# Reordering the per-window linear steps (output projection, MLP input turn, V projection, next attention input) and gating the shared normalised-row buffer in the host-side scheduler

A Trainium2 kernel in Tile, reviewed for correctness before it was run.

## The reference

~~~python
import numpy as np
import jax
import jax.numpy as jnp
def _softmax(x, axis=-1):
    return jax.nn.softmax(x, axis=axis)
def _gelu(x):
    return jax.nn.gelu(x, approximate=True)
def _silu(x):
    return jax.nn.silu(x)
def _sigmoid(x):
    return jax.nn.sigmoid(x)
def _layernorm(x, axis=-1, eps=1e-05):
    m = jnp.mean(x, axis=axis, keepdims=True)
    v = jnp.var(x, axis=axis, keepdims=True)
    return (x - m) / jnp.sqrt(v + eps)
def _scatter_add(tgt, idx, src, axis=0):
    return tgt.at[idx].add(src)
def _segment_sum(src, seg, n):
    return jax.ops.segment_sum(src, seg, n)
kernel_name = 'mk_cond_seq_d1_seqx_r2_4bd396'
def setup_inputs(seed: int=0):
    np.random.seed(seed)
    _w = jnp.asarray
    def _rec_inputs():
        import jax
        import jax.numpy as jnp
        _rk = jax.random.key(seed)
        x = -0.0002928 + 1 * jax.random.normal(jax.random.fold_in(_rk, 1), (8, 1024, 512), jnp.float32)
        _lenS = 1024 - jax.random.randint(jax.random.fold_in(_rk, 7), (8,), 0, max(1, 1024 // 4) + 1, jnp.int32)
        _lenS2 = 1024 - jax.random.randint(jax.random.fold_in(_rk, 8), (8,), 0, max(1, 1024 // 4) + 1, jnp.int32)
        cond_1024 = 0.0061147 + 1.02565 * jax.random.normal(jax.random.fold_in(_rk, 11), (8, 512), jnp.float32)
        return (x, cond_1024)
    x, cond_1024 = _rec_inputs()
    def _L0_cond_setup():
        import jax, jax.numpy as jnp
        import numpy as np
        D = 512
        H = 16
        HD = 4 * D
        B, T = (4, 512)
        EPS = 1e-05
        def _layernorm(x, g, b):
            mu = jnp.mean(x, axis=-1, keepdims=True)
            var = jnp.mean(jnp.square(x - mu), axis=-1, keepdims=True)
            return (x - mu) * jax.lax.rsqrt(var + EPS) * g + b
        def _attention(x, Wqkv, Wproj, bproj):
            b, t, c = x.shape
            hd = c // H
            qkv = (x @ Wqkv).reshape(b, t, 3, H, hd).transpose(2, 0, 3, 1, 4)
            q, k, v = (qkv[0], qkv[1], qkv[2])
            scale = hd ** (-0.5)
            scores = jnp.einsum('bhqd,bhkd->bhqk', q, k) * scale
            causal = jnp.tril(jnp.ones((t, t), bool))
            scores = jnp.where(causal, scores, -jnp.inf)
            attn = jax.nn.softmax(scores, axis=-1)
            out = jnp.einsum('bhqk,bhkd->bhqd', attn, v)
            out = out.transpose(0, 2, 1, 3).reshape(b, t, c)
            return out @ Wproj + bproj
        key = jax.random.key(seed)
        ks = jax.random.split(key, 12)
        s = 0.02
        return {'x': jax.random.normal(ks[0], (B, T, D), jnp.float32), 'condition': jax.random.normal(ks[1], (B, D), jnp.float32), 'Wqkv': jax.random.normal(ks[2], (D, 3 * D), jnp.float32) * s, 'Wproj': jax.random.normal(ks[3], (D, D), jnp.float32) * s, 'bproj': jnp.zeros((D,), jnp.float32), 'W1': jax.random.normal(ks[4], (D, HD), jnp.float32) * s, 'b1': jnp.zeros((HD,), jnp.float32), 'W2': jax.random.normal(ks[5], (HD, D), jnp.float32) * s, 'b2': jnp.zeros((D,), jnp.float32), 'g1': jnp.ones((D,), jnp.float32), 'be1': jnp.zeros((D,), jnp.float32), 'g2': jnp.ones((D,), jnp.float32), 'be2': jnp.zeros((D,), jnp.float32), 'Wada': jax.random.normal(ks[6], (D, 6 * D), jnp.float32) * s, 'bada': jax.random.normal(ks[7], (6 * D,), jnp.float32) * s}
    _L0_cond_all = _L0_cond_setup()
    _L0_cond_in = {k: v for k, v in _L0_cond_all.items() if k in ('Wqkv', 'Wproj', 'bproj', 'W1', 'b1', 'W2', 'b2', 'g1', 'be1', 'g2', 'be2', 'Wada', 'bada')}
    del _L0_cond_all
    return {'x': x, 'cond_1024': cond_1024, 'L0_cond_Wqkv': _L0_cond_in['Wqkv'], 'L0_cond_Wproj': _L0_cond_in['Wproj'], 'L0_cond_bproj': _L0_cond_in['bproj'], 'L0_cond_W1': _L0_cond_in['W1'], 'L0_cond_b1': _L0_cond_in['b1'], 'L0_cond_W2': _L0_cond_in['W2'], 'L0_cond_b2': _L0_cond_in['b2'], 'L0_cond_g1': _L0_cond_in['g1'], 'L0_cond_be1': _L0_cond_in['be1'], 'L0_cond_g2': _L0_cond_in['g2'], 'L0_cond_be2': _L0_cond_in['be2'], 'L0_cond_Wada': _L0_cond_in['Wada'], 'L0_cond_bada': _L0_cond_in['bada']}
def reference(x, cond_1024, L0_cond_Wqkv, L0_cond_Wproj, L0_cond_bproj, L0_cond_W1, L0_cond_b1, L0_cond_W2, L0_cond_b2, L0_cond_g1, L0_cond_be1, L0_cond_g2, L0_cond_be2, L0_cond_Wada, L0_cond_bada):
    import jax
    import jax.numpy as jnp
    def _L0_cond_ref(x, condition, Wqkv, Wproj, bproj, W1, b1, W2, b2, g1, be1, g2, be2, Wada, bada):
        import jax, jax.numpy as jnp
        import numpy as np
        D = 512
        H = 16
        HD = 4 * D
        B, T = (4, 512)
        EPS = 1e-05
        def _layernorm(x, g, b):
            mu = jnp.mean(x, axis=-1, keepdims=True)
            var = jnp.mean(jnp.square(x - mu), axis=-1, keepdims=True)
            return (x - mu) * jax.lax.rsqrt(var + EPS) * g + b
        def _attention(x, Wqkv, Wproj, bproj):
            b, t, c = x.shape
            hd = c // H
            qkv = (x @ Wqkv).reshape(b, t, 3, H, hd).transpose(2, 0, 3, 1, 4)
            q, k, v = (qkv[0], qkv[1], qkv[2])
            scale = hd ** (-0.5)
            scores = jnp.einsum('bhqd,bhkd->bhqk', q, k) * scale
            causal = jnp.tril(jnp.ones((t, t), bool))
            scores = jnp.where(causal, scores, -jnp.inf)
            attn = jax.nn.softmax(scores, axis=-1)
            out = jnp.einsum('bhqk,bhkd->bhqd', attn, v)
            out = out.transpose(0, 2, 1, 3).reshape(b, t, c)
            return out @ Wproj + bproj
        mod = jax.nn.silu(condition) @ Wada + bada
        sh_a, sc_a, gt_a, sh_m, sc_m, gt_m = jnp.split(mod, 6, axis=1)
        xn = _layernorm(x, g1, be1)
        xm = xn * (1.0 + sc_a[:, None, :]) + sh_a[:, None, :]
        x = x + gt_a[:, None, :] * _attention(xm, Wqkv, Wproj, bproj)
        xn = _layernorm(x, g2, be2)
        xm = xn * (1.0 + sc_m[:, None, :]) + sh_m[:, None, :]
        h = jax.nn.gelu(xm @ W1 + b1, approximate=False)
        x = x + gt_m[:, None, :] * (h @ W2 + b2)
        return x
    x = _L0_cond_ref(x, cond_1024, L0_cond_Wqkv, L0_cond_Wproj, L0_cond_bproj, L0_cond_W1, L0_cond_b1, L0_cond_W2, L0_cond_b2, L0_cond_g1, L0_cond_be1, L0_cond_g2, L0_cond_be2, L0_cond_Wada, L0_cond_bada)
    return x
_drawn_inputs = setup_inputs
def setup_inputs(seed=0):
    import zlib
    import numpy as np
    out = dict(_drawn_inputs(seed))
    spreads = {'L0_cond_bproj': (0.0, 0.281),
     'L0_cond_b1': (0.0, 0.533),
     'L0_cond_b2': (0.0, 0.32),
     'L0_cond_g1': (1.0, 0.6),
     'L0_cond_be1': (0.0, 0.8),
     'L0_cond_g2': (1.0, 0.6),
     'L0_cond_be2': (0.0, 0.8)}
    factors = {'L0_cond_Wqkv': 3.113, 'L0_cond_Wproj': 3.082, 'L0_cond_bada': 8.0}
    for name, (base, spread) in spreads.items():
        noise = np.random.default_rng([zlib.crc32(name.encode()), seed]).standard_normal(out[name].shape)
        drawn = base * np.exp(spread * noise) if base else spread * noise
        out[name] = jnp.asarray(drawn.astype(out[name].dtype))
    for name, factor in factors.items():
        out[name] = (out[name] * factor).astype(out[name].dtype)
    return out
~~~

## The kernel before

This version passed the check below.

Parts that the change does not touch are left out, as marked.

~~~python
from contextlib import ExitStack
import concourse.bass as bass
import concourse.tile as tile
from concourse import mybir
from concourse.bass import ts
from concourse.masks import make_causal_mask, make_identity
from concourse._compat import with_exitstack
F32 = mybir.dt.float32
BF16 = mybir.dt.bfloat16
AF = mybir.ActivationFunctionType
ALU = mybir.AluOpType
AX = mybir.AxisListType
PSUM = bass.MemoryType.PSUM
H = 16
EPS = 1e-5
MASKED = -1e30
@with_exitstack
def kernel_body(
    ctx: ExitStack,
    tc: tile.TileContext,
    x: bass.AP,
    cond: bass.AP,
# ... lines 23 to 36 left out
):
    nc = tc.nc
    B, T, D = x.shape
    HD = W1.shape[1]
    P = 128
    hd = D // H
    scale = float(hd) ** -0.5
    TB = 512
    NTT = TB // P
    NHALF = T // TB
    NC = D // P
    NF = HD // P
    HPG = P // hd
    NMOD = 6 * NC
    NQ = HD // D
    HB = D // 2
    RING = 8
    const = ctx.enter_context(tc.tile_pool(name="const", bufs=1))
    wp = ctx.enter_context(tc.tile_pool(name="wp", bufs=RING))
    kvp = ctx.enter_context(tc.tile_pool(name="kvp", bufs=3))
    act = ctx.enter_context(tc.tile_pool(name="act", bufs=2))
    xrp = ctx.enter_context(tc.tile_pool(name="xrp", bufs=2))
    pp = ctx.enter_context(tc.tile_pool(name="pp", bufs=1))
    rowp = ctx.enter_context(tc.tile_pool(name="rowp", bufs=1))
    tmp = ctx.enter_context(tc.tile_pool(name="tmp", bufs=2))
    small = ctx.enter_context(tc.tile_pool(name="small", bufs=2))
    kept = ctx.enter_context(tc.tile_pool(name="kept", bufs=1, space=bass.MemoryType.DRAM))
    ps_st = ctx.enter_context(tc.tile_pool(name="ps_st", bufs=1, space=PSUM))
    ps_po = ctx.enter_context(tc.tile_pool(name="ps_po", bufs=1, space=PSUM))
    ps_l = ctx.enter_context(tc.tile_pool(name="ps_l", bufs=1, space=PSUM))
    ctx.enter_context(tc.manual_schedule())
    blocks = [(b, h) for b in range(B) for h in range(NHALF)]
    NB = len(blocks)
# ... lines 70 to 73 left out
    NEVER = float("inf")
    SYNC, PIPE, SWITCH, TABLE = 100, 250, 150, 1283
    COLUMN = 0.84
# ... lines 77 to 85 left out
    def note(engine, ns, reads=(), writes=(), port=False):
# ... lines 87 to 91 left out
        if engine == "POOL":
            pool_spans.append((start, end))
            del pool_spans[:-16]
        for k in reads:
# ... lines 96 to 108 left out
    def note_act(ns, func, reads=(), writes=()):
        if func is not None and table[0] != func:
            table[0] = func
            ns += TABLE
# ... lines 113 to 129 left out
    banks = [ps_l.tile([P, TB], F32, tag=f"l{i}", name=f"bank_{i}") for i in range(3)]
    live = [False] * len(banks)
    BANK = "a bank"
    def bank_at():
        free = [left.get(("l", i), 0.0) for i in range(3) if not live[i]]
        return min(free, default=NEVER)
    def lin_bank():
        i = min(
            (i for i in range(3) if not live[i]),
            key=lambda i: left.get(("l", i), 0.0),
        )
        live[i] = True
# ... lines 142 to 166 left out
    MM = 853
    TR = 108
# ... lines 169 to 181 left out
        + [("sums", "v", 0), ("at", 1), ("v", 0)],
        0: [("load_xa", 2), ("preps",), ("k", 1), ("norm_a", 2), ("gates", "a"), ("q", 1)]
        + [("mod", 3), ("at", 2), ("v", 1), ("load_xr", 0), ("mod", 4), ("columns_m",), ("gates", "m")],
    }
    late = []
    for w in range(1, NB):
        n = w - 1
        m = mlp_steps(n)
        even = blocks[n][1] == 0
        rows_a = [("rows", blocks[n][0], "a")] if even else []
        rows_m = [("rows", blocks[n][0], "m")] if even else []
        own = m[:1] + ([("load_xa", w + 2)] if w + 2 < NB else []) + m[1:3]
        own += [("norm_a", w + 2)] if w + 2 < NB else []
        if w == NB - 1:
            steps = late[:1] + rows_a + [("proj", n), ("mt", n)] + late[1:]
            steps += [("v", w)] + rows_m + own + m[3:5] + [("load_xr", w)] + m[5:6]
            late = m[6:]
        else:
            steps = late + [("v", w)] + rows_a + [("proj", n), ("mt", n), ("k", w + 1)]
            if w == 2:
                steps = late + [("v", w), ("k", w + 1)] + rows_a + [("proj", n), ("mt", n)]
            if w == 1:
                steps = rows_a + [("k", w + 1), ("proj", n), ("mt", n)]
            steps += [("q", w + 1)] + rows_m + own
            at = [("at", w + 2)] if w + 2 < NB else []
            if blocks[w][1] == 0:
                steps += m[3:5] + [("load_xr", w)]
                late = m[5:6] + at + m[6:]
            else:
                steps += m[3:5] + [("load_xr", w)] + m[5:6] + at
                late = m[6:]
        plan[w] = steps
    n = NB - 1
    plan[NB] = [late[0], ("beside", late[1]), ("proj", n), ("mt", n)] + mlp_steps(n)
    kept_sums = {}
    column_source = {"k": (Wqkv, 1), "q": (Wqkv, 0), "v": (Wqkv, 2)}
    def source_of(step):
        kind = step[0]
        if kind == "u":
            return W1, step[-1]
        return column_source[kind]
    ORDER = ("A11", "A12", "S2", "S1", "S3", "S4", "A22")
    DOWN_ORDER = (("A11", "S1"), ("S4", "A12"), ("S2",), ("S3", "A22"))
    AT = {"A11": (0, 0), "A12": (1, 0), "A22": (1, 1)}
    FULL = {"A11": (0, 0), "A12": (1, 0), "A21": (0, 1), "A22": (1, 1)}
    RAW = ((0, 0), (1, 0), (0, 1), (1, 1))
    GATES = {"a": (2, bproj), "m": (5, b2)}
    def raw_step(step):
        return step[0] in ("k", "q", "v") and step[1] == 0
    def pieces_of(step):
        kind = step[0]
# ... lines 233 to 236 left out
        if kind == "beside":
            return pieces_of(step[1])
        if kind == "proj":
            return [(Wproj, 0, k) for k in range(NC)]
        if kind == "d":
# ... lines 242 to 254 left out
    order = [at for w in range(-1, NB + 1) for step in plan[w] for at in pieces_of(step)]
    costs = {"at": 16 * TR, "mt": 16 * TR, "gates": 4 * MM, "mod": 32 * TR}
    costs.update({kind: 16 * MM for kind in ("proj",)})
    costs.update({kind: 14 * MM for kind in ("k", "q", "v", "u")})
    def planned_time(w):
# ... lines 260 to 262 left out
    def fetch():
        while len(ring) < len(order) and (len(ring) < RING or len(ring) - RING in used):
            i = len(ring)
            at = order[i]
            is_sum = isinstance(at[2], str)
            if is_sum and (id(at[0]), *at[1:]) not in kept_sums:
                return
            w = wp.tile([P, D], F32, tag="w", name=f"w_{i}")
# ... lines 271 to 274 left out
            else:
                nc.sync.dma_start(w, rows_of(*at))
            ring.append(w)
    def take(count):
        i = taken[0]
# ... lines 280 to 290 left out
    cond_sb = tmp.tile([P, TB], F32, tag="y", name="cond_sb")[:B, :]
    nc.sync.dma_start(cond_sb, cond)
    vecs = [(g1, NC), (be1, NC), (g2, NC), (be2, NC), (bproj, NC), (b2, NC), (b1, NF), (bada, NMOD)]
    n_rows = sum(n for _, n in vecs)
    rows = tmp.tile([P, TB], F32, tag="y", name="rows")[:n_rows, :P]
    at, r0 = [], 0
    for v, n in vecs:
        nc.scalar.dma_start(rows[r0 : r0 + n, :], v.rearrange("(c p) -> c p", p=P))
        at.append(r0)
        r0 += n
    O_G1, O_BE1, O_G2, O_BE2, O_BPROJ, O_B2, O_B1, O_BADA = at
    by_pe = {f"m{n}" for n in range(NB)} | {"a0", "a1"}
    Q = P // NTT
    def hat_tile(key):
        return tmp.tile([P, NTT, D], F32, tag="hat", name=f"hat_{key}", bufs=1)
    def load_x(n):
        b, h = blocks[n]
        rows = hat_tile(f"a{n}")
        for t in range(NTT):
            some = x[b, h * TB + t * P : h * TB + (t + 1) * P, :]
            if f"a{n}" in by_pe:
                nc.sync.dma_start(rows[:, t, :], some)
            else:
                nc.sync.dma_start(rows[ts(t, Q), :, :], some.rearrange("(t i) d -> i t d", i=Q))
        return rows
    x_pre = {0: load_x(0)}
    fetch()
    ident = const.tile([P, P], F32, tag="ident", name="ident")
    make_identity(nc, ident)
    mask = const.tile([P, P], F32, tag="mask", name="mask")
    make_causal_mask(nc, mask, MASKED)
    eps = const.tile([P, 1], F32, tag="eps", name="eps")
    nc.gpsimd.memset(eps, EPS)
    ones = const.tile([P, hd], F32, tag="ones", name="ones")
    nc.gpsimd.memset(ones, 1.0)
    minus_half = const.tile([P, NTT], F32, tag="minus_half", name="minus_half")
    nc.gpsimd.memset(minus_half, -0.5)
    minus_ones = const.tile([P, P], BF16, tag="minus_ones", name="minus_ones")
    nc.gpsimd.memset(minus_ones, -1.0)
    mcols = const.tile([P, NTT, P], BF16, tag="mcols", name="mcols")
    nc.gpsimd.memset(mcols, 0.0)
    ident_b = const.tile([P, P], BF16, tag="ident_b", name="ident_b")
    nc.vector.tensor_copy(ident_b, ident)
    cond_act = tmp.tile([P, TB], F32, tag="top", name="cond_act", bufs=1)[:B, :]
    nc.scalar.activation(cond_act, cond_sb, AF.Silu)
    warm = const.tile([P, 1], F32, tag="warm", name="warm")
# ... lines 337 to 341 left out
    condT = const.tile([P, NC, B], F32, tag="condT", name="condT")
# ... lines 343 to 345 left out
    cols = const.tile([P, n_rows], F32, tag="cols", name="cols")
    nc.vector.tensor_copy(cols, pcols)
    modT = const.tile([P, NMOD, B], F32, tag="modT", name="modT")
# ... lines 349 to 374 left out
    def norm_columns(name, shift_at, gain_at, o_g, o_b):
        gain = const.tile([P, NC, B], F32, tag=f"gain{name}", name=f"gain{name}")
        shift = const.tile([P, NC, B], F32, tag=f"shift{name}", name=f"shift{name}")
        one_plus = small.tile([P, NC, B], F32, tag="onep", name=f"onep{name}")
# ... lines 379 to 386 left out
    def gates(kind):
# ... lines 388 to 393 left out
        b_gate = tmp.tile([P, D], F32, tag="y", name=f"b_gate_{kind}")[:B, :]
        b_out = tmp.tile([P, D], F32, tag="y", name=f"b_out_{kind}")[:B, :]
# ... lines 396 to 413 left out
        for name, row in ((f"g{kind}", b_gate), (f"gb{kind}", b_out)):
            kept_rows[name] = kept.tile([B, D], F32, tag=f"kept_{name}", name=f"kept_{name}")
            nc.sync.dma_start(kept_rows[name], row)
    def gate_broadcasts(b, kind):
        name = f"g{kind}"
        row = rowp.tile([P, D], F32, tag=f"row{name}", name=f"row_{name}_{b}")
        nc.sync.dma_start(row, kept_rows[name][b : b + 1, :].to_broadcast([P, D]))
        gate_rows[name] = row
    def bias_row(n, kind):
        b = blocks[n][0]
        row = rowp.tile([P, D], F32, tag="rowgb", name=f"row_gb{kind}_{n}")
# ... lines 425 to 431 left out
    def run_jobs(everything=False):
        while jobs and (
            everything or (now["DVE"] <= now["PE"] and due(jobs[0][1]) <= now["PE"])
        ):
            jobs.pop(0)[0]()
    act_jobs = []
    def run_act_jobs(everything=False):
        while act_jobs and (
            everything or (min(now["ACT"], now["DVE"]) <= now["PE"] and due(act_jobs[0][1]) <= now["PE"])
        ):
            act_jobs.pop(0)[0]()
    pool_jobs = []
    def run_pool_jobs(everything=False):
        while pool_jobs and (
            everything or (now["POOL"] <= now["PE"] and due(pool_jobs[0][1]) <= now["PE"])
        ):
            pool_jobs.pop(0)[0]()
# ... lines 449 to 452 left out
            job()
        else:
            excursions.insert(0 if first else len(excursions), (job, reads))
    def run_excursions(limit=None):
        n = len(excursions) if limit is None else min(limit, len(excursions))
        for _ in range(n):
            excursions.pop(0)[0]()
    def hurry():
        while jobs and due(jobs[0][1]) <= now["PE"] + 500:
            jobs.pop(0)[0]()
        while act_jobs and due(act_jobs[0][1]) <= now["PE"] + 500:
            act_jobs.pop(0)[0]()
        while excursions and due(excursions[0][1]) <= now["PE"] + 500:
            excursions.pop(0)[0]()
    hats = {}
    def normalize(tiles, key, sources):
        for t in range(NTT):
            written["hat", key, t] = NEVER
        mv = small.tile([P, NTT, 2], F32, tag="mv", name=f"mv_{key}")
        rstd = small.tile([P, NTT], F32, tag="rstd", name=f"rstd_{key}")
        offset = small.tile([P, NTT], F32, tag="offset", name=f"offset_{key}")
        def statistics(t):
            st = small.tile([P, nc.vector.BN_STATS_DIM], F32, tag="st", name=f"st_{key}_{t}")
            nc.vector.bn_stats(st, tiles[:, t, :])
            nc.vector.bn_aggr(mv[:, t, :], st)
            note("DVE", 850, [sources[t]], [("mv", key)])
            if t < NTT - 1:
                return
            if alone[0]:
                root()
                for i in range(NTT):
                    apply_tile(i)
                return
            power()
            for i in range(NTT):
                act_jobs.append((lambda i=i: apply_tile(i), [("rstd", key)]))
        def root():
            nc.scalar.activation(rstd, mv[:, :, 1], AF.Sqrt, bias=eps)
            note_act(300, "sqrt", [("mv", key)], [("rstd", key)])
            nc.vector.reciprocal(rstd, rstd)
            nc.vector.scalar_tensor_tensor(offset, mv[:, :, 0], -1.0, rstd, ALU.mult, ALU.mult)
            note("DVE", 360, [("rstd", key)], [("rstd", key)], port=True)
        def power():
            nc.gpsimd.tensor_scalar(rstd, mv[:, :, 1], EPS, None, ALU.add)
            nc.gpsimd.tensor_tensor(rstd, rstd, minus_half, ALU.pow)
            nc.gpsimd.tensor_scalar(offset, mv[:, :, 0], -1.0, None, ALU.mult)
            nc.gpsimd.tensor_tensor(offset, offset, rstd, ALU.mult)
            note("POOL", 1500, [("mv", key)], [("rstd", key)])
        to = [None]
        def apply_tile(t):
            if t == 0:
                hats[key] = to[0] = hat_tile(key) if key[0] == "m" else tiles
            xh, xt = to[0][:, t, :], tiles[:, t, :]
            reads, writes = [("rstd", key)], [("hat", key, t)]
            if (key == "a0" and t % 2) if alone[0] else sooner(reads, writes, 700, 800) == "DVE":
                nc.vector.tensor_scalar(
                    xh, xt, rstd[:, t : t + 1], offset[:, t : t + 1], ALU.mult, ALU.add
                )
                note("DVE", 700, reads, writes, port=True)
            else:
                nc.scalar.activation(
                    xh, xt, AF.Identity, bias=offset[:, t : t + 1], scale=rstd[:, t : t + 1]
                )
                note_act(800, None, reads, writes)
        for t in range(NTT):
            add_job(lambda t=t: statistics(t), [sources[t]], key[0] == "m")
    def normalize_tile(xt, key, t, source):
        mv = small.tile([P, 2], F32, tag="mv1", name=f"mv_{key}_{t}")
        rstd = small.tile([P, 1], F32, tag="rstd1", name=f"rstd_{key}_{t}")
        offset = small.tile([P, 1], F32, tag="offset1", name=f"offset_{key}_{t}")
        st = small.tile([P, nc.vector.BN_STATS_DIM], F32, tag="st", name=f"st_{key}_{t}")
        nc.vector.bn_stats(st, xt)
        nc.vector.bn_aggr(mv, st)
        note("DVE", 850, [source], [("mv", key, t)])
        nc.scalar.activation(rstd, mv[:, 1:2], AF.Sqrt, bias=eps)
        note_act(300, "sqrt", [("mv", key, t)], [("rstd", key, t)])
        written["hat", key, t] = NEVER
        def apply():
            nc.vector.reciprocal(rstd, rstd)
            nc.vector.scalar_tensor_tensor(offset, mv[:, 0:1], -1.0, rstd, ALU.mult, ALU.mult)
            note("DVE", 360, [("rstd", key, t)], [("rstd", key, t)], port=True)
            if t == 0:
                hats[key] = hat_tile(key)
            nc.scalar.activation(hats[key][:, t, :], xt, AF.Identity, bias=offset, scale=rstd)
            note_act(800, None, [("rstd", key, t)], [("hat", key, t)])
        return apply
    def turn(key, rows, xm):
        small_blocks = xm.rearrange("p c n -> p (c n)")
        by_tile = small_blocks.rearrange("p (m h t i) -> p h m t i", m=NTT, h=NC, t=NTT)
        written["blocks", key] = NEVER
        def turn_tile(t):
            into = by_tile[:, :, :, t, :]
            nc.vector.transpose(into, rows[:, t, :].rearrange("p (h m i) -> p h m i", m=NTT, i=Q))
            done = [("blocks", key)] if t == NTT - 1 else []
            note("DVE", 620, [("hat", key, t)], done)
        for t in range(NTT):
            add_job(lambda t=t: turn_tile(t), [("hat", key, t)], key[0] == "m")
        yield [("blocks", key)], []
        held = kept.tile([P, NTT * D], F32, tag=f"held_{turns[0] % 2}", name=f"held_{key}")
# ... lines 552 to 560 left out
    HOLDING = 8000
    turns = [0]
    def modulated(key, gain, shift, b, guards):
        for t in ("B11", "B21", "B22", "T1", "T2", "T3", "T4"):
            written[key, t] = NEVER
        turned = key not in by_pe
        if turned:
            yield [*(("hat", key, t) for t in range(NTT)), *guards], []
        else:
            yield [("hat", key, 0), *guards], [BANK]
        got = hats.pop(key)
        xm = act.tile([P, NC, TB], F32, tag="xm", name=f"xm_{key}")
        sums = act.tile([P, 3, 2, HB], F32, tag="t", name=f"t_{key}")
# ... lines 574 to 588 left out
        for c in range(NC):
# ... lines 590 to 597 left out
            else:
                if c:
                    yield [("hat", key, 0)], [BANK]
                bank = lin_bank()
                source, out, values = ("l", bank), xm[:, c, :], banks[bank]
                for t in range(NTT):
                    if t:
                        yield [("hat", key, t)], []
                    nc.tensor.transpose(banks[bank][:, ts(t, P)], got[:, t, ts(c, P)], ident)
                    note_pe(TR, "whole", [("hat", key, t)], [("l", bank)])
            writes = [at["B11"], at["T1"]] if c < 2 else [at["B21"], at["B22"]]
            if sooner([source], writes, 770, 780) == "DVE":
                nc.vector.tensor_scalar(
                    out, values, gain[:, c, b : b + 1], shift[:, c, b : b + 1],
                    ALU.mult, ALU.add,
                )
                note("DVE", 770, [source], writes, port=turned)
            else:
                nc.scalar.activation(
                    out, values, AF.Identity,
                    bias=shift[:, c, b : b + 1], scale=gain[:, c, b : b + 1],
                )
                note_act(780, None, [source], writes)
            if not turned:
                live[bank] = False
            if c == 1:
                nc.vector.tensor_tensor(part["T1"], part["T1"], part["B11"], ALU.subtract)
                note("DVE", 700, [at["B11"], at["T1"]], [at["T1"]], port=True)
        nc.vector.tensor_tensor(part["T2"], part["B22"], part["T1"], ALU.subtract)
        note("DVE", 700, [at["B22"], at["T1"]], [at["T2"]], port=True)
        for out, a, b in (("T3", "T2", "B11"), ("T4", "B21", "T2")):
            either(part[out], part[a], part[b], ALU.subtract, [at[a], at[b]], [at[out]])
    def accumulate(pairs, reads=(), close=True):
        yield reads, [BANK]
        bank = lin_bank()
        for i, (lhsT, rhs) in enumerate(pairs):
            if i:
                yield [], []
            matmul(banks[bank], lhsT, rhs, i == 0, close and i == len(pairs) - 1, reads, bank)
        return bank
    qTs, kTs, vs = {}, {}, {}
    projected, valued = set(), set()
    xm_of, hTs, hidden = {}, {}, set()
    SUMS = (("S1", "A21", "A22", ALU.add), ("S2", "S1", "A11", ALU.subtract),
            ("S3", "A11", "A21", ALU.subtract), ("S4", "A12", "S2", ALU.subtract))
    LABEL = {id(Wqkv): "qkv", id(W1): "up", id(W2): "down"}
    def keep(w, i, a, piece):
        at = kept.tile([P, D], F32, tag=f"kept_{LABEL[id(w)]}_{i}_{a}", name=f"kept_{LABEL[id(w)]}_{i}_{a}")
        kept_sums[id(w), i, a] = at
        nc.sync.dma_start(at, piece)
    def weight_sums(step, part):
        w, i = source_of(step)
        stage = act.tile([P, NC, TB], F32, tag="hT", name=f"sums_{step[0]}_{i}", bufs=NQ)
# ... lines 651 to 658 left out
    IN_PLACE = (("A22", "A21", "A22", ALU.add, "S1"), ("A21", "A11", "A21", ALU.subtract, "S3"),
                ("A11", "A22", "A11", ALU.subtract, "S2"), ("A12", "A12", "A11", ALU.subtract, "S4"))
    def preparation():
        todo = [(w, i) for w in (W1, W2) for i in range(NQ)]
        loaded = []
        def load(w, i):
            stage = act.tile([P, NC, TB], F32, tag="hT", name=f"prep_{LABEL[id(w)]}_{i}", bufs=NQ)
            got = {}
            for j, kf in enumerate(RAW):
                a = next(a for a in ("A11", "A12", "A21", "A22") if FULL[a] == kf)
                got[a] = stage[:, j, :]
                nc.sync.dma_start(got[a].rearrange("p (k n) -> p k n", n=HB), quarter(w, i, *kf))
            loaded.append((w, i, got, now["PE"] + 12000))
        load(*todo.pop(0))
        while loaded:
# ... lines 674 to 684 left out
    def run_preparation(everything=False):
        while prepared[0] is not None:
            if not everything and (
                now["PE"] < prepared[0][1] or min(now["POOL"], now["DVE"]) > now["PE"]
            ):
# ... lines 690 to 703 left out
    def strassen(step, x, dest, target, row, done):
# ... lines 705 to 713 left out
        def product(a, t, bank=None):
            start = bank is None
            reads = [(x, t)] + ([("sums", *step, a)] if raw and a[0] == "S" else [])
            for i in range(2):
                for k in range(2):
# ... lines 719 to 723 left out
                    else:
                        yield reads, [("l", bank)]
                    if a in at_of and a not in w:
                        w[a] = halves(at_of[a])
                    first, second = w[a][:, k, :], xm_of[x][t][:, k, :]
                    lhsT, rhs = (second, first) if row else (first, second)
                    matmul(
                        banks[bank][:, ts(i, HB)], lhsT[:, ts(i, P)], rhs,
                        start and i + k == 0, k == 1, reads, bank,
                    )
            if a in at_of:
# ... lines 735 to 738 left out
        def partial(kind):
            return tmp.tile([P, 2, HB], F32, tag=kind, name=f"{kind}_{name}", bufs=1)
# ... lines 741 to 744 left out
        before = tail_key[0]
        early = written.get(before, 0.0) == NEVER
        if early:
            a = yield from product("A12", "B21", a)
            copy_out(dest(0, 0), a, blocks_of(a), [target])
        b = yield from product("S2", "T2")
        if written.get(before, 0.0) == NEVER:
            yield [before], []
        u2 = partial("u2")
# ... lines 754 to 763 left out
        def tail():
# ... lines 765 to 771 left out
            done()
        written[key] = NEVER
        tail_key[0] = key
        start(tail())
    def project_T(step, store, pool, tag, done):
        n = step[1]
        if tag == "kT" and n == 3:
            dst = act.tile([P, NC, TB], F32, tag="hT", name=f"{tag}_early_{n}", bufs=NQ)
            done = lambda: start(move_k(n))
        else:
            dst = pool.tile([P, NC, TB], F32, tag=tag, name=f"{tag}_{n}")
        store[n] = dst
        yield from strassen(
            step,
            f"a{n}",
            lambda f, t: dst[:, half(f, 2), half(t, HB)],
            (tag, n),
            False,
            done,
        )
    def project_v(step):
        n = step[1]
        early = n == 2
        if not early:
            yield [("free for v", n)], []
        def valued_now():
            valued.add(n)
# ... lines 799 to 801 left out
        if early:
            v = act.tile([P, NTT, D], F32, tag="hT", name=f"v_early_{n}", bufs=NQ)
        else:
            v = kvp.tile([P, NTT, D], F32, tag="v", name=f"v_{n}", bufs=2)
        vs[n] = v
        yield from strassen(
            step,
            f"a{n}",
            lambda f, t: v[:, half(t, 2), half(f, HB)],
            ("v", n),
            True,
            valued_now,
        )
    def move_k(n):
        yield [("free for v", n - 1)], []
        k = kvp.tile([P, NC, TB], F32, tag="kT", name=f"kT_{n}")
        nc.sync.dma_start(k, kTs[n])
# ... lines 819 to 821 left out
    def move_v(n):
        yield [("free for v", n)], []
        v = kvp.tile([P, NTT, D], F32, tag="v", name=f"v_{n}", bufs=2)
        nc.sync.dma_start(v, vs[n])
# ... lines 826 to 835 left out
    LANDING = 10000
    def add_to(xt, other, reads, writes, op=ALU.add):
        either(xt, xt, other, op, [*reads, *writes], writes)
    def project_out(n):
# ... lines 840 to 845 left out
        def begin(t):
            bank = yield from accumulate(
                [(attT[:, c, ts(t, P)], piece(at[c])) for c in range(NC - 1)], [("att", n)], False
            )
            begun.append(bank)
        for t, xt in enumerate(tiles):
            if last:
# ... lines 853 to 864 left out
            y = tmp.tile([P, D], F32, tag="y", name=f"y_{n}_{t}", bufs=2)
            ky = y_key("proj", True)
            combine_out(y, bank, banks[bank], gate_rows["ga"], [("row", "ga")], [ky], ALU.mult)
            if last:
# ... lines 869 to 884 left out
    def up(step):
# ... lines 886 to 898 left out
        if (n, q) == (0, 0):
            yield ["prepared up"], []
        written["g", n, q] = NEVER
        hT = act.tile([P, NC, TB], F32, tag="hT", name=f"hT_{n}_{q}", bufs=NQ)
        hTs[n, q] = hT
        yield from strassen(
            step,
            f"m{n}",
            lambda f, t: hT[:, half(f, 2), half(t, HB)],
            ("h", n, q),
            False,
# ... lines 910 to 932 left out
    def load_xr(n):
        if n > 1:
            yield [("stored", n - 2)], []
        xr = xrp.tile([P, NTT, D], F32, tag="xr", name=f"xr_{n}")
# ... lines 937 to 945 left out
        for t in range(NTT):
            job = lambda t=t: add_to(xr[:, t, :], gate_rows["gba"], [row], [("xr", n, t)])
            pool_jobs.append((job, [("xr", n, t), row]))
        written["xr begun", n] = 0.0
    def down(n, part):
# ... lines 951 to 989 left out
        def last_product(u3, next_pieces):
# ... lines 991 to 999 left out
            for m in range(2):
# ... lines 1001 to 1012 left out
                y = tmp.tile([P, HB], F32, tag="y", name=f"y_last_{m}")
# ... lines 1014 to 1020 left out
        def stage(kind, tag, bufs=1):
            return tmp.tile([P, 2, HB], F32, tag=tag, name=f"{kind}_d_{n}", bufs=bufs)
# ... lines 1023 to 1075 left out
    def perform(step):
# ... lines 1077 to 1099 left out
        elif kind == "sums":
            sum_weights(step[1:])
        elif kind == "mt":
            n = step[1]
            guards = [("v done", n + 1)]
            start(modulated(f"m{n}", *columns_of["m"], blocks[n][0], guards))
        elif kind == "k":
            if step[1] != 3:
                yield [("free for k", step[1])], []
            yield from project_T(step, kTs, kvp, "kT", lambda: None)
        elif kind == "q":
            yield from project_T(step, qTs, act, "qT", lambda: projected.add(step[1]))
        elif kind == "v":
            yield from project_v(step)
        elif kind == "preps":
            prepared[0] = [preparation(), 0.0]
            written["prepared up"] = written["prepared"] = NEVER
        elif kind == "rows":
            gate_broadcasts(*step[1:])
        elif kind == "proj":
            yield from project_out(step[1])
        elif kind == "u":
# ... lines 1122 to 1137 left out
    def start(it):
        thread = [it, None]
        sides.append(thread)
        advance(thread)
    def wait_of(need):
# ... lines 1143 to 1149 left out
    def linear_wait():
        return min((wait_of(thread[1]) for thread in threads()), default=NEVER)
    def work():
        if linear_wait() == NEVER:
            run_jobs(True)
            run_act_jobs(True)
            run_jobs(True)
            run_excursions()
        if linear_wait() == NEVER:
            run_preparation(True)
        assert linear_wait() < NEVER
        before = spent[0]
        advance(min(threads(), key=lambda thread: wait_of(thread[1])))
        done_linear[0] += spent[0] - before
        run_jobs()
# ... lines 1165 to 1179 left out
    def step_aside(reads, writes):
        while threads():
            if linear_wait() == NEVER:
                hurry()
            own, other = wait_of((reads, writes)), linear_wait()
# ... lines 1185 to 1189 left out
            work()
        while BANK in writes and bank_at() == NEVER:
            work()
        run_jobs()
# ... lines 1194 to 1196 left out
    TRIANGLE = [[0], [1, 3], [2]]
    groups = [(n, g) for n in range(NB) for g in range(NC)]
    def score_units(n, g):
        h = blocks[n][1]
        whole = [[(qt, kh, 0, TB, g)] for kh in range(h) for qt in range(NTT)]
        for tri in TRIANGLE:
            parts, at = [], 0
            for i in tri:
                w = TB - i * P
                parts.append((NTT - 1 - i, h, at, w, g))
                at += w
            if tri == [2]:
                if g % 2:
                    continue
                parts.append((*parts[0][:2], at, w, g + 1))
            whole.append(parts)
        return [(n, g, parts) for parts in whole]
    def weight_units(n, g):
        h = blocks[n][1]
        whole = [[(k, 0, TB, g)] for k in range(h * NTT)]
        for tri in TRIANGLE:
            parts, at = [], 0
            for i in tri:
                parts.append((h * NTT + i, at, TB - i * P, g))
                at += TB - i * P
            if tri == [2]:
                if g % 2:
                    continue
                parts.append((parts[0][0], at, TB - 2 * P, g + 1))
            whole.append(parts)
        return whole
    units = [u for ng in groups for u in score_units(*ng)]
# ... lines 1229 to 1243 left out
    def scores(n, g, parts):
        h = blocks[n][1]
        for gg in {part[4]: None for part in parts}:
            if (n, gg) not in maxima:
                maxima[n, gg] = small.tile([P, 2, NTT, HPG], F32, tag="mx", name=f"mx_{n}_{gg}")
        reads = [("qT", n), ("kT", n - h + parts[0][1])]
        if (
            linear_wait() > 3000
            and not any(live)
            and wait_of((reads, ["st"])) > wait_of((reads, [BANK])) + 1000
        ):
            scores_by_heads(n, g, parts, reads)
# ... lines 1256 to 1289 left out
    def scores_at_once(n, g, parts, reads):
        h = blocks[n][1]
        step_aside(reads, ["st"])
        sc = ps_st.tile([P, HPG, TB], F32, tag="st", name=f"sc_{n}_{g}_{parts[0][0]}_{parts[0][1]}")
# ... lines 1294 to 1315 left out
    def split_maxima(n, g, h):
# ... lines 1317 to 1320 left out
        rest = small.tile([P, NTT, HPG], F32, tag="rest", name=f"rest_{n}_{g}")
# ... lines 1322 to 1331 left out
        for _ in range(4):
            if on_pool:
                note("POOL", 250, [("mx", n, g)], [("rows", n, g)])
            else:
                note("DVE", 180, [("mx", n, g)], [("rows", n, g)], port=True)
        rows_due.append((n, g))
    def maxima_rows():
        while rows_due:
# ... lines 1340 to 1350 left out
            row = tmp.tile([P, TB], BF16, tag="mrow", name=f"mrow_{n}_{g}")
# ... lines 1352 to 1358 left out
    def weights_T(n, g, parts):
# ... lines 1360 to 1363 left out
        st = ps_st.tile([P, HPG, TB], F32, tag="st", name=f"st_{n}_{g}_{parts[0][0]}")
# ... lines 1365 to 1390 left out
        pT = pp.tile([P, HPG, TB], F32, tag=f"p{slot}", name=f"pT_{n}_{g}_{parts[0][0]}")
# ... lines 1392 to 1408 left out
    def weigh(n, g, parts, pT, slot, last):
# ... lines 1410 to 1412 left out
        if parts[0][0] == 0:
            outs[n, g] = ps_po.tile([P, TB], F32, tag="o", name=f"po_{n}_{g}")
# ... lines 1415 to 1428 left out
    def finish(n, g):
# ... lines 1430 to 1444 left out
        top = tmp.tile([P, TB], F32, tag="top", name=f"top_{n}_{g}", bufs=1)
        rec = tmp.tile([P, TB], F32, tag="rec", name=f"rec_{n}_{g}", bufs=1)
# ... lines 1447 to 1471 left out
        def quotient():
            invert(3)
            if n == NB - 1 and g == NC - 2:
                nc.vector.tensor_tensor(qTs[n][:, g, :], top, rec, ALU.mult)
                note("DVE", 700, [kr, "top"], [("att", n)], port=True)
# ... lines 1477 to 1481 left out
        for i in range(3):
            add_job(lambda i=i: invert(i), [kr], g == NC - 1)
        add_job(quotient, [kr], g == NC - 1)
    shared = {}
    def add_weights(n, g, parts, pT, slot):
        if (n, g) == first_end:
            unadded.append((parts, pT, slot))
            return
        acc, first = totals[n, g]
        for _, c0, w, _ in parts:
            for j in range(HPG):
                into = acc[:, j, TB - w :]
                keys = [("p", slot)], [("acc", n, g), ("p", first)]
                if j % 2 and (n, g) == groups[-1]:
                    nc.vector.tensor_tensor(into, into, pT[:, j, c0 : c0 + w], ALU.add)
                    note("DVE", 150 + 2 * w, *keys, port=True)
# ... lines 1498 to 1500 left out
    def attend():
        previous = None
        for n in range(NB):
# ... lines 1504 to 1506 left out
            for g in range(NC):
# ... lines 1508 to 1510 left out
                for k in range(n_slots):
                    upto = len(units)
                    if nxt < len(groups):
                        lo, m = first_unit[groups[nxt]], len(score_units(*groups[nxt]))
                        upto = lo + min(m, -(-(k + 2) * m // over))
                        if (n, g) == (0, NC - 1) and k < n_slots - 1:
                            upto = lo + k
                        if k == n_slots - 1 and nxt + 1 < len(groups):
                            upto += max(1, len(score_units(*groups[nxt + 1])) // n_slots)
                    slots.append((g, k, n_slots, upto))
            mine += sum(score_need(*unit) for unit in units[unit_at[0] : slots[-1][3]])
            stream["rate"] = planned_time(n) / mine * (0.7 if n == 0 else 1.0)
            written["free for k", n + 2 if n % 2 else n + 1] = 0.0
            written["free for k", n + 1] = 0.0
            for g, k, n_slots, upto in slots:
                parts = weight_units(n, g)[k]
                while rows_due and any((n, part[3]) not in m_rows for part in parts):
                    maxima_rows()
                pT, slot = weights_T(n, g, parts)
# ... lines 1530 to 1534 left out
                for i in (n, n + 1) if h == 0 else (n,):
                    written["free for v", i] = 0.0
                if k > 0:
                    add_weights(n, g, [part for part in parts if part[3] == g], pT, slot)
# ... lines 1539 to 1552 left out
    def close(n, g, parts, pT, slot, last):
        until(lambda: n - blocks[n][1] + parts[-1][0] // NTT in valued)
        own, other = [[part for part in parts if (part[3] == g) == of] for of in (True, False)]
        weigh(n, g, own, pT, slot, last)
        if other:
            shared[n, g + 1] = other, pT, slot
        elif parts[0][0] > 0 and (n, g) != first_end:
            free_p.append(slot)
        if parts[0][0] == 0:
# ... lines 1562 to 1616 left out
_INS = [
# ... lines 1618 to 1633 left out
_OUTS = [((8, 1024, 512), "float32")]
def kernel(**inputs):
# ... lines 1636 to 1642 left out
    for name in _INS:
        a = _np.ascontiguousarray(inputs[name])
        arrays[f"in_{name}_dram"] = a
        args.append(
            nc.dram_tensor(
# ... lines 1648 to 1650 left out
    for i, (shape, dtype) in enumerate(_OUTS):
        dt = _mybir.dt.from_np(_np.dtype(dtype))
        args.append(nc.dram_tensor(f"out_{i}_dram", shape, dt, kind="ExternalOutput").ap())
# ... lines 1654 to 1659 left out
~~~

## The change

The change moves the output projection of the previous block, and the start of its MLP input, ahead of the last down-projection part and of the V projection, so that normalisation and transposes run behind that work. The turn of the attention input two blocks ahead also starts earlier, directly after the first down part. Because the MLP rows and the attention rows share the one-slot `hat` buffer, a scheduler key `hat free` is added. Loading attention rows closes it, the last modulated column opens it, and the MLP normalisation waits for it.

~~~diff
--- before.py
+++ after.py
@@ -196,18 +196,18 @@
             steps = late[:1] + rows_a + [("proj", n), ("mt", n)] + late[1:]
             steps += [("v", w)] + rows_m + own + m[3:5] + [("load_xr", w)] + m[5:6]
             late = m[6:]
         else:
-            steps = late + [("v", w)] + rows_a + [("proj", n), ("mt", n), ("k", w + 1)]
+            steps = late[:-1] + rows_a + [("proj", n), ("mt", n)] + late[-1:] + [("v", w), ("k", w + 1)]
             if w == 2:
                 steps = late + [("v", w), ("k", w + 1)] + rows_a + [("proj", n), ("mt", n)]
             if w == 1:
                 steps = rows_a + [("k", w + 1), ("proj", n), ("mt", n)]
             steps += [("q", w + 1)] + rows_m + own
             at = [("at", w + 2)] if w + 2 < NB else []
             if blocks[w][1] == 0:
                 steps += m[3:5] + [("load_xr", w)]
-                late = m[5:6] + at + m[6:]
+                late = at + m[5:]
             else:
                 steps += m[3:5] + [("load_xr", w)] + m[5:6] + at
                 late = m[6:]
         plan[w] = steps
@@ -305,8 +305,9 @@
         return tmp.tile([P, NTT, D], F32, tag="hat", name=f"hat_{key}", bufs=1)
     def load_x(n):
         b, h = blocks[n]
         rows = hat_tile(f"a{n}")
+        written["hat free"] = NEVER
         for t in range(NTT):
             some = x[b, h * TB + t * P : h * TB + (t + 1) * P, :]
             if f"a{n}" in by_pe:
                 nc.sync.dma_start(rows[:, t, :], some)
@@ -467,8 +468,9 @@
     hats = {}
     def normalize(tiles, key, sources):
         for t in range(NTT):
             written["hat", key, t] = NEVER
+        free = ["hat free"] if key[0] == "m" else []
         mv = small.tile([P, NTT, 2], F32, tag="mv", name=f"mv_{key}")
         rstd = small.tile([P, NTT], F32, tag="rstd", name=f"rstd_{key}")
         offset = small.tile([P, NTT], F32, tag="offset", name=f"offset_{key}")
         def statistics(t):
@@ -484,9 +486,9 @@
                     apply_tile(i)
                 return
             power()
             for i in range(NTT):
-                act_jobs.append((lambda i=i: apply_tile(i), [("rstd", key)]))
+                act_jobs.append((lambda i=i: apply_tile(i), [("rstd", key), *free]))
         def root():
             nc.scalar.activation(rstd, mv[:, :, 1], AF.Sqrt, bias=eps)
             note_act(300, "sqrt", [("mv", key)], [("rstd", key)])
             nc.vector.reciprocal(rstd, rstd)
@@ -619,8 +621,10 @@
                 )
                 note_act(780, None, [source], writes)
             if not turned:
                 live[bank] = False
+            if c == NC - 1 and key[0] == "a":
+                written["hat free"] = 0.0
             if c == 1:
                 nc.vector.tensor_tensor(part["T1"], part["T1"], part["B11"], ALU.subtract)
                 note("DVE", 700, [at["B11"], at["T1"]], [at["T1"]], port=True)
         nc.vector.tensor_tensor(part["T2"], part["B22"], part["T1"], ALU.subtract)
~~~

## The check

The check is the build for the chip, then a run in the instruction-level simulator with its race detector on. The run must end, and the outputs must be finite and agree with the reference within bounds. The ways it can end:

A. it passes
B. a data race: two accesses to the same memory (SBUF, PSUM or DRAM) that nothing orders, a PSUM bank conflict among them
C. a semaphore race: a wait that different increments can meet, or an increment or clear that is not ordered with a wait and can change what the wait sees
D. deadlock or hang: instructions wait on each other for ever, whether the build finds the cycle, the simulator stops, or the run times out
E. NaN or inf turns up in an output or on the way
F. wrong values: finite, but they differ from the reference by more than the check allows
G. a read of memory that was never written or still holds another tile's data, or an access out of bounds
H. the build refuses the kernel: no space, an operand or instruction that the hardware rules do not allow, or a check of the builder such as low-precision accumulation
I. the chip stops the program with an error

## The review, before the run

The kernel runs under `manual_schedule()`, so emission order is program order and Tile adds the waits. A misplaced step is therefore unlikely to race. The main danger is a tile's first write being emitted before the last reads of the slot's old owner, which can be a cycle.

**Plan contents.** The slicing `m[:1]`, `m[1:3]`, `m[3:5]`, `m[5:6]`, `m[6:]`, together with `late[0]`/`late[1]` in `plan[NB]`, implies eight MLP steps. The four-entry `DOWN_ORDER` suggests u0..u3, d0..d3.
- Odd w≥3: `at(w+1), d1, d2, rows, proj, mt, d3, v, k`.
- Even w≥4: `d2, proj, mt, d3, v, k`.
- For w=14, `at` is empty, so `late = at + m[5:]` equals the old list and w=15 is unchanged. Windows 1 and 2 are unchanged.
- No step is lost or doubled, and `order` for the weight ring is built from the same `plan`.

**`xm` and `t`, two slots each.** When `at(w+1)` starts, u3 of the older MLP block has been emitted, so its slot is free. When `mt(n)` starts, a{w} (v pending) and a{w+1} fill both slots, so m{n} must follow v(w). That now rests on `guards = [("v done", n + 1)]`, which `modulated` awaits before `xm = act.tile(...)`. The key must start as NEVER. Its initialisation is not shown, and the visible default `written.get(before, 0.0)` would let an unset key pass. This deserves the least trust. The old w=15 window already put `mt` before `v`, but a slot was free there, so it does not prove the guard.

**`hat`, one slot.**
- `load_xa(w+2)` follows u0(n), which needs all of m{n}, so the m rows have been read.
- In the other direction, m{n} must not be written before a{w+2} is turned. The margin shrank: for even w≥4 only d2 separates `at` from `proj`.
- `load_x` sets `written["hat free"] = NEVER`. It becomes 0.0 at `c == NC - 1` for "a" keys, after all row reads on either path. The "m" apply jobs list it.
- - From window 1 on, a{w+1} is completed before k and q, hence before the next `load_x`, so there an old opening cannot overwrite a new closing.

**Forced path.** `work()` calls `run_act_jobs(True)` before `run_excursions()` when every thread waits for NEVER, and that ignores `hat free`.
- Worst case is even w, second slot, `until(... in valued)`: d2, proj, d3 and v run in one burst while turn tiles may sit in `jobs`.
- Through that burst the main thread or v's tail has a finite wait, so nothing is forced. `free for v` should already be open after the first slot closes the previous block.
- Afterwards k(w+1) waits for a{w+1} and `mt` waits for `hat`. `step_aside` then calls `hurry()`, which runs due jobs and excursions and leaves NEVER act jobs alone. The turn finishes and the gate opens.
- `act_jobs` is FIFO. If m applies queued ahead of a{w+1} applies it would jam. But `norm_a` precedes u3, d0 and d1 in the preceding window, and the linear stream is paced, so the a jobs should be gone.

**Attention output.** `proj` waits for `("att", n)`. At w=15 it already followed a single step, so running ahead to it was exercised.

**Interleaving with the down parts.**
- At w=15 `proj` and `mt` already sat between d1 and d2, across a batch change. Hence gate rows, `rowgb`, `xr` and `y` tolerate proj(n) before d3(n-1).
- No PSUM bank is carried from d2 to d3, and turned `at` threads take none.
- `rows_m` still follows d3. `load_xr(w)` still follows d3 of block w-2, so `("stored", n - 2)` is reachable.
- hT slots: d3(n-1) still precedes u0(n).

**Numerics, shapes, dtypes.** No instruction changes. Delayed applies read `xr`; the gated-bias add must stay behind them, and the u steps still follow `mt`.

Chances: A 0.72, B 0.01, C 0.01, D 0.18, E 0.01, F 0.03, G 0.02, H 0.02, I 0.00.

Forecast: A

## The result

The version passed the check. It also gave the right result on a Trainium2 chip.

## An earlier try

An earlier version of this change deadlocked:

~~~text
DeadlockException: Deadlock detected!
Tile hat_m2_7249 (needed by I-7250, InstActivation from kernel.py::513) is waiting for a slot of tag 'hat' of pool 'tmp' (bufs=1); all of that tag's slots are held by hat_a4_5827.
Tile w_226_7396 (needed by I-7397, InstDMACopy from kernel.py::274) is waiting for a slot of tag 'w' of pool 'wp' (bufs=8); all of that tag's slots are held by w_217_7192, w_219_7242, w_220_7269, w_221_7288, w_222_7306, w_223_7333, w_224_7356, w_225_7394.
If the tiles on a line above must be live at the same time, raise bufs= for their tag or give some of them another tag.
  line 1654, in kernel: with _tile.TileContext(nc) as tc:
~~~

From that version to this one:

~~~diff
--- before.py
+++ after.py
@@ -200,19 +200,19 @@
             steps = late[:-1] + rows_a + [("proj", n), ("mt", n)] + late[-1:] + [("v", w), ("k", w + 1)]
             if w == 2:
                 steps = late + [("v", w), ("k", w + 1)] + rows_a + [("proj", n), ("mt", n)]
             if w == 1:
                 steps = rows_a + [("k", w + 1), ("proj", n), ("mt", n)]
             steps += [("q", w + 1)] + rows_m + own
             at = [("at", w + 2)] if w + 2 < NB else []
             if blocks[w][1] == 0:
                 steps += m[3:5] + [("load_xr", w)]
-                late = m[5:6] + at + m[6:]
+                late = at + m[5:]
             else:
                 steps += m[3:5] + [("load_xr", w)] + m[5:6] + at
                 late = m[6:]
         plan[w] = steps
     n = NB - 1
     plan[NB] = [late[0], ("beside", late[1]), ("proj", n), ("mt", n)] + mlp_steps(n)
     kept_sums = {}
     column_source = {"k": (Wqkv, 1), "q": (Wqkv, 0), "v": (Wqkv, 2)}
     def source_of(step):
@@ -300,18 +300,19 @@
         r0 += n
     O_G1, O_BE1, O_G2, O_BE2, O_BPROJ, O_B2, O_B1, O_BADA = at
     by_pe = {f"m{n}" for n in range(NB)} | {"a0", "a1"}
     Q = P // NTT
     def hat_tile(key):
         return tmp.tile([P, NTT, D], F32, tag="hat", name=f"hat_{key}", bufs=1)
     def load_x(n):
         b, h = blocks[n]
         rows = hat_tile(f"a{n}")
+        written["hat free"] = NEVER
         for t in range(NTT):
             some = x[b, h * TB + t * P : h * TB + (t + 1) * P, :]
             if f"a{n}" in by_pe:
                 nc.sync.dma_start(rows[:, t, :], some)
             else:
                 nc.sync.dma_start(rows[ts(t, Q), :, :], some.rearrange("(t i) d -> i t d", i=Q))
         return rows
     x_pre = {0: load_x(0)}
     fetch()
@@ -462,36 +463,37 @@
             jobs.pop(0)[0]()
         while act_jobs and due(act_jobs[0][1]) <= now["PE"] + 500:
             act_jobs.pop(0)[0]()
         while excursions and due(excursions[0][1]) <= now["PE"] + 500:
             excursions.pop(0)[0]()
     hats = {}
     def normalize(tiles, key, sources):
         for t in range(NTT):
             written["hat", key, t] = NEVER
+        free = ["hat free"] if key[0] == "m" else []
         mv = small.tile([P, NTT, 2], F32, tag="mv", name=f"mv_{key}")
         rstd = small.tile([P, NTT], F32, tag="rstd", name=f"rstd_{key}")
         offset = small.tile([P, NTT], F32, tag="offset", name=f"offset_{key}")
         def statistics(t):
             st = small.tile([P, nc.vector.BN_STATS_DIM], F32, tag="st", name=f"st_{key}_{t}")
             nc.vector.bn_stats(st, tiles[:, t, :])
             nc.vector.bn_aggr(mv[:, t, :], st)
             note("DVE", 850, [sources[t]], [("mv", key)])
             if t < NTT - 1:
                 return
             if alone[0]:
                 root()
                 for i in range(NTT):
                     apply_tile(i)
                 return
             power()
             for i in range(NTT):
-                act_jobs.append((lambda i=i: apply_tile(i), [("rstd", key)]))
+                act_jobs.append((lambda i=i: apply_tile(i), [("rstd", key), *free]))
         def root():
             nc.scalar.activation(rstd, mv[:, :, 1], AF.Sqrt, bias=eps)
             note_act(300, "sqrt", [("mv", key)], [("rstd", key)])
             nc.vector.reciprocal(rstd, rstd)
             nc.vector.scalar_tensor_tensor(offset, mv[:, :, 0], -1.0, rstd, ALU.mult, ALU.mult)
             note("DVE", 360, [("rstd", key)], [("rstd", key)], port=True)
         def power():
             nc.gpsimd.tensor_scalar(rstd, mv[:, :, 1], EPS, None, ALU.add)
             nc.gpsimd.tensor_tensor(rstd, rstd, minus_half, ALU.pow)
@@ -614,18 +616,20 @@
                 note("DVE", 770, [source], writes, port=turned)
             else:
                 nc.scalar.activation(
                     out, values, AF.Identity,
                     bias=shift[:, c, b : b + 1], scale=gain[:, c, b : b + 1],
                 )
                 note_act(780, None, [source], writes)
             if not turned:
                 live[bank] = False
+            if c == NC - 1 and key[0] == "a":
+                written["hat free"] = 0.0
             if c == 1:
                 nc.vector.tensor_tensor(part["T1"], part["T1"], part["B11"], ALU.subtract)
                 note("DVE", 700, [at["B11"], at["T1"]], [at["T1"]], port=True)
         nc.vector.tensor_tensor(part["T2"], part["B22"], part["T1"], ALU.subtract)
         note("DVE", 700, [at["B22"], at["T1"]], [at["T2"]], port=True)
         for out, a, b in (("T3", "T2", "B11"), ("T4", "B21", "T2")):
             either(part[out], part[a], part[b], ALU.subtract, [at[a], at[b]], [at[out]])
     def accumulate(pairs, reads=(), close=True):
         yield reads, [BANK]
~~~

## Which parts matter

Each of these was run through the same check:

- the change without its part at lines 200 to 200 (from `steps = late + [("v", w)] + rows_a + [("proj", n), ("mt", n), ("k", w `) of the kernel before: passed the check
- the change without its part at lines 209 to 209 (from `late = m[5:6] + at + m[6:]`) of the kernel before: passed the check
- the change without its part at lines 309 to 309 (from `for t in range(NTT):`) of the kernel before: passed the check

## Why

The riskiest place is the `hat` tag. It has one slot (`bufs=1`), shared by the attention rows from `load_x` and the normalised MLP rows that `apply_tile` writes.

The earlier try broke there. It had the new window order, the old `late = m[5:6] + at + m[6:]`, and no `hat free` key. Take `mlp_steps` as four up and four down steps; its body is left out. Window 2 (block 2, first half) then leaves d1(1), at(4), d2(1), d3(1). Window 3 begins d1, at(4), d2, rows, proj(2), mt(2), d3, v(3), k(4). So only one down part lies between starting the turn of a4 and the projection that produces m2.

In code order, `hat_a4_5827` is the holder and comes first. The write of `hat_m2_7249` by I-7250 comes later. The reads of hat_a4 that were still owed must lie behind I-7250. The write waits for the slot, and the slot waits for reads placed after the write. The report does not name those reads. Likely candidates are the `nc.vector.transpose` calls in `turn_tile`, which are queued as jobs, while m statistics pass `key[0] == "m"` and so enter ahead of them. The weight line, with its waiter numbered 7396, looks like a consequence.

The part runs decide which measure holds:
- Restoring line 209 gives exactly the earlier try plus the gate, and it passes. The gate alone therefore removes the deadlock.
- Dropping `written["hat free"] = NEVER` leaves a key that is only ever set to 0.0, so no line closes the gate. This passes too. Starting `at` before d1 is therefore enough alone.
- Restoring line 200 passes, so the final version does not depend on the new order.

The gate works through `[("rstd", key), *free]`. A value of NEVER makes the job not due in `run_act_jobs` and `hurry()`. It opens at `c == NC - 1` for "a" keys. By then the turned rows have been transposed, and on either path the last column's reads of the row tile are emitted. Opening at an early column would open the gate while later columns still have to read the row tile (not run). Without the opening line the key would stay NEVER, and of the calls shown only the forced `run_act_jobs(True)` would move the jobs (not run).

The `xm` ring has two slots. With `mt` before `v`, m{n} must wait for v(w), which `guards = [("v done", n + 1)]` asks for. The passing runs support this guard, and the earlier report names no `xm` tile. Where the key is first set to NEVER is left out.

The PSUM, race and value risks are closed by the passing check. The diff edits no instruction; it alters the emission order, and through `sooner` that can also change which engine runs a step.

The evidence does not settle three things:
- With the gate inert, even windows from w=4 on still have only d2 between `at` (last in the previous window) and `proj`, and they pass. Distance alone does not explain the failure; the pacing lies in lines left out.
- Whether the gate ever delays a job in the final version is not shown.
- Removing both measures from the final version is the earlier try itself, so no run tells whether a smaller step forward of `at` would do.

## On a chip

The version also gave the right result on a Trainium2 chip, so correctness there rests on that result as well as the simulator. Nothing shown gives a time, so whether the new order is faster is open.

## The review in hindsight

The forecast was right. The deciding step was the `hat` item. It read both directions of the one-slot tag (in the second it wrote a{w+2} where a{w+1} is the old owner, as m2 and a4 in window 3 show), found that "The margin shrank", and then closed the danger with `written["hat free"] = NEVER`, the opening at `c == NC - 1` and the gate on the m apply jobs. The run with line 209 restored confirms that this gate is enough by itself. Its opening remark, that a first write emitted before the old owner's last reads can make a cycle, is the shape of the earlier try's deadlock.

It gave least trust to `("v done", n + 1)`, whose first value is not shown; that doubt was fair, though the tag that deadlocked in the earlier try was `hat`. The real gap is that it credited the gate but not the earlier start of `at`. It listed the odd window as "`at(w+1), d1, d2, rows, proj, mt, d3, v, k`" without saying that moving `at` ahead of d1 is itself a second protection. The run with the gate never closing shows that it is.

The forced path that ignores the gate was rightly named as a hole. The passing runs show that it does no harm here.

## What to carry to other kernels

When emission order is set by hand and two kinds of tile share a one-slot tag, moving a producer earlier can put its first write before the old owner's last reads, and the build deadlocks if those reads lie behind that write on its engine or depend on work that does. For each step moved, list what still has to read the shared slot and find the line that holds the new write back. To learn which of several protections carries the weight, take them out one at a time and then together: here, under the new window order, either the gate or the earlier start was enough, and the version lacking both deadlocked, which the single removals would not have shown.
